# A change to a kernel

A Trainium2 kernel in raw Bass. Each change is traced through the code before it is run; then its result is given, and at the end why.

## The inputs

From the reference program:

~~~python
kernel_name = 'mk_prb_d1_jaxref_r8_eb7d6d'
~~~

The reference program's inputs, by name, type and shape:

~~~text
L0_attn_x: float32 [4, 1024, 128]
L0_attn_norm_g: float32 [128]
L0_attn_norm_b: float32 [128]
L0_attn_qw: float32 [128, 128]
L0_attn_kw: float32 [128, 128]
L0_attn_vw: float32 [128, 128]
L0_attn_ow: float32 [128, 128]
L0_attn_ob: float32 [128]
L0_attn_ffn_norm_g: float32 [128]
L0_attn_ffn_norm_b: float32 [128]
L0_attn_w1: float32 [256, 128]
L0_attn_b1: float32 [256]
L0_attn_w2: float32 [128, 256]
L0_attn_b2: float32 [128]
L0_ffn_wqkv: float32 [2, 128, 1536]
L0_ffn_q_scale: float32 [2, 64]
L0_ffn_k_scale: float32 [2, 64]
L0_ffn_wo: float32 [2, 512, 128]
L0_ffn_ln_g: float32 [2, 128]
L0_ffn_ln_b: float32 [2, 128]
L0_ffn_w1: float32 [2, 128, 682]
L0_ffn_b1: float32 [2, 682]
L0_ffn_w2: float32 [2, 341, 128]
L0_ffn_b2: float32 [2, 128]
~~~

## The kernel

This version passes the check below. Parts that the changes do not touch are left out, as marked.

~~~python
from contextlib import ExitStack
import concourse.bass as bass
import numpy as np
from concourse import mybir
F32 = mybir.dt.float32
BF16 = mybir.dt.bfloat16
ALU = mybir.AluOpType
ACT = mybir.ActivationFunctionType
AX = mybir.AxisListType
P = 128
NB = 4
T = 1024
NT = T // P
D = 128
# ... lines 15 to 18 left out
DEPTH = 2
H, DH = 8, 64
INNER = H * DH
WIN = 64
HID = int(D * 4 * 2 / 3)
CHUNKS = [(0, 128), (128, 128), (256, HID - 256)]
NC = len(CHUNKS)
# ... lines 26 to 32 left out
def constants():
# ... lines 34 to 64 left out
    tab = tab.reshape(NT, P, 4, DH).transpose(1, 0, 2, 3)
    own = (i[:WIN, None] >= i[None, :WIN])
    before = (i[:WIN, None] <= i[None, :WIN])
    first = np.concatenate([own, np.zeros_like(before)], 1)
    even = np.concatenate([own, before], 1)
    odd = np.concatenate([before, own], 1)
# ... lines 71 to 74 left out
def need(eng, sem, value):
    if isinstance(value, int) and value <= 0:
        return
    eng.wait_ge(sem, value)
def program(nc, a, out):
    with ExitStack() as ctx:
        def sb(name, shape, dt=F32):
            return ctx.enter_context(nc.sbuf_tensor(name, shape, dt))
        def sem(name):
            return ctx.enter_context(nc.semaphore(name))
# ... lines 85 to 95 left out
        hidden = sb("hidden", [P, NC * NB * P])
        mask32 = hidden[:, 0:MASK_END]
        mask16 = sb("mask16", [P, MASK_END], BF16)
        tab = sb("tab", [P, NT, 4, DH])
        gain = hidden[:, MASK_END:MASK_END + DEPTH * 2 * DH].rearrange("p (l g d) -> p l g d", l=DEPTH, g=2)
        rope = [sb("rope0", [P, NT, 4, DH]), tab]
        warm = sb("warm", [P, 3])
        half_neg = sb("half_neg", [P, NB * NT])
        wqkv = sb("wqkv", [P, DEPTH, 3 * INNER])
        wo = sb("wo", [P, DEPTH, 4, D])
        w1 = sb("w1", [P, DEPTH, 2 * HID])
        w2 = sb("w2", [P, DEPTH, NC, D])
        b1c = sb("b1c", [P, DEPTH, 2, NC])
# ... lines 109 to 115 stand in the diff
        x = sb("x", [P, NB, NT, D])
        x1T = x[:, :, :, :].rearrange("p b t d -> p b (t d)")
        xnT = sb("xnT", [P, NB, 1 + T])
        x2T = sb("x2T", [P, NB, 1 + T])
        mv = sb("mv", [P, NT, NB, 2])
        vpe = sb("vpe", [P, NT, NB])
        rstd = sb("rstd", [P, NT, NB])
        cbst = [sb("cbst0", [P, NB, 2, 6]), sb("cbst1", [P, NB, NT, 6])]
# ... lines 124 to 129 left out
        gsc = [sb(f"gsc{k}", [P, NB]) for k in range(2)]
        gsh = [sb(f"gsh{k}", [P, NB]) for k in range(2)]
# ... lines 132 to 149 left out
        xr = sb("xr", [P, NB, 1 + P])
# ... lines 151 to 155 left out
        hs = hn
        hnT = sb("hnT", [P, NB * P])
        gg = sb("gg", [P, 2, NB * P])
        hf = hidden[:, :].rearrange("p (k n) -> p k n", k=NC)
        xa = sb("xa", [P, NB, P])
# ... lines 161 to 167 left out
        state = sb("state", [P, NB, BL])
        vx = sb("vx", [P, 2, NBL, P])
        kx = hidden[:, 0:2 * INNER].rearrange("p (u c j n) -> p u c j n", u=2, c=NBL, j=NG)
        qx = prT[:, :, :].rearrange("p h n -> p (h n)").rearrange("p (u c g n) -> p u c g n", u=2, c=NBL, g=NG)
# ... lines 172 to 178 stand in the diff
        xs = sb("xs", [P, NB, D])
        osb = aqkT[:, :, :, :].rearrange("p u g n -> p (u g) n")
        pQK = ctx.enter_context(nc.psum_tensor("pQK", [P, 1024], F32))
        pV = ctx.enter_context(nc.psum_tensor("pV", [P, 512], F32))
        pT = ctx.enter_context(nc.psum_tensor("pT", [P, 1024], F32))
        pS = ctx.enter_context(nc.psum_tensor("pS", [P, 1024], F32))
        pM = ctx.enter_context(nc.psum_tensor("pM", [P, 512], F32))
        ffn_banks = (pT, pS, pT)
        xn_banks = (pM, pV)
# ... lines 188 to 191 left out
        x_ld = [sem(f"x_ld{b}") for b in range(NB)]
        cst_ld, tab_ld, aw_ld, wqkv_ld, w1_ld, w_ld, gain_ld, col_ld = (
            sem(n) for n in ("cst_ld", "tab_ld", "aw_ld", "wqkv_ld", "w1_ld", "w_ld", "gain_ld", "col_ld"))
        memset_done, mask_done = sem("memset_done"), sem("mask_done")
        xst_done, st_done, var_done, rstd_done, xn_done, xnt_mm, xnt_ev, cs_done = (
            sem(n) for n in ("xst_done", "st_done", "var_done", "rstd_done", "xn_done", "xnt_mm", "xnt_ev", "cs_done"))
        awt_mm, awt_ev, be_mm, be_done, w1g_done, rope_done = (
            sem(n) for n in ("awt_mm", "awt_ev", "be_mm", "be_done", "w1g_done", "rope_done"))
        gn = [{n: sem(f"gn{k}_{n}") for n in ("agg", "dve", "mm", "var", "rs", "done")} for k in range(2)]
        LS = {n: sem(n) for n in (
            "carried", "v_kept", "h_ready", "qk_mm", "v_mm", "sq_done", "ss_done", "mul_done", "max_ss", "rn_done", "add_done",
            "qkn_done", "t_mm", "t_ev", "v_ev", "s_mm", "mx_done", "sub_done", "exp_done",
            "pt_mm", "pt_ev", "o_mm", "rec_done", "o_done", "ot_mm", "ot_ev", "wo_mm", "xr_carried", "xr_done", "hs",
            "ln_mm", "ln_bst", "ln_st", "ln_eps", "ln_rs", "hn_done", "hnt_mm", "hnt_ev", "ag_mm", "gelu_done",
            "hf_done", "w2_mm", "x2_done")}
# ... lines 207 to 213 stand in the diff
        def need_apart(eng, sem, value):
            if isinstance(value, int):
                return need(eng, sem, value)
            register = eng.to_reg(value)
            eng.wait_ge(cst_ld, 32)
            eng.wait_ge(sem, register)
        def counted(eng, value):
            return value if isinstance(value, int) else eng.to_reg(value)
        def step_count(step):
            return NT * step[0] + step[1]
        def count(step, b):
# ... lines 225 to 230 stand in the diff
            step = new if k >= 0 else old
            return (step, k % NB, count(step, k % NB)) if step else None
        def run_bodies(eng, body):
            body((0, 0), None, None)
            body((0, 1), (0, 0), None)
            for t in range(2, NT):
                body((0, t), (0, t - 1), (0, t - 2))
            body((1, 0), (0, NT - 1), (0, NT - 2))
            body((1, 1), (1, 0), (0, NT - 1))
            for t in range(2, NT):
                body((1, t), (1, t - 1), (1, t - 2))
            body(None, (1, NT - 1), (1, NT - 2))
            body(None, None, (1, NT - 1))
        @block.sync
        def _(sp):
# ... lines 246 to 252 left out
            for l in range(DEPTH):
                sp.dma_start(wo[:, l, :, :], a["L0_ffn_wo"][l].rearrange("(c p) d -> p c d", p=P)).then_inc(w_ld, 16)
                sp.dma_start(w2[:, l, 0:2, :], a["L0_ffn_w2"][l, 0:2 * P, :].rearrange("(c p) d -> p c d", p=P)).then_inc(w_ld, 16)
                sp.dma_start(w2[0:CHUNKS[2][1], l, 2, :], a["L0_ffn_w2"][l, 2 * P:HID, :]).then_inc(w_ld, 16)
            sp.dma_start(xs[:, :, :], x_steps[0]).then_inc(G["xs"], 16)
            sp.wait_ge(G["osb"], 1)
            sp.dma_start(out_steps[0], osb[:, :, :]).then_inc(G["out"], 16)
            with sp.Fori(1, NT) as t:
                sp.wait_ge(G["out"], 16 * t)
                sp.dma_start(xs[:, :, :], x_steps[t]).then_inc(G["xs"], 16)
# ... lines 263 to 269 stand in the diff
                if is_first(old):
# ... lines 271 to 276 stand in the diff
                return
            if old and k == NB - 1:
                pool_ln(eng, old)
            if new:
                n = count(new, k)
                pool_norm(eng, n, k)
                pool_add(eng, n, k)
                pool_scale(eng, n, k)
        def pool_norm(eng, n, k):
            S = LS
            need_apart(eng, S["ss_done"], n + 1)
# ... lines 288 to 290 left out
        def pool_ln(eng, step):
            S, ct = LS, step_count(step)
            need_apart(eng, S["ln_st"], NB * ct + NB)
            eng.tensor_scalar(lvar[:, :], lmv[:, :, 1], EPS, None, ALU.add).then_inc(S["ln_eps"], 1)
            eng.wait_ge(S["ln_eps"], ct + 1)
            eng.tensor_tensor(lrs[:, :], lvar[:, :], half_neg[:, 0:NB], ALU.pow).then_inc(S["ln_rs"], 1)
        def pool_add(eng, n, k):
            S = LS
            eng.wait_ge(S["mul_done"], 2 * n + 2)
            eng.tensor_tensor(m1[:, k % 2, :], m1[:, k % 2, :], m2[:, :], ALU.add).then_inc(S["add_done"], 1)
        def pool_scale(eng, n, k):
# ... lines 302 to 304 left out
            need(eng, S["t_mm"], 2 * (n - 1))
            eng.tensor_tensor(qkn[:, k % 2, :].rearrange("p (h d) -> p h d", d=DH),
                              m1[:, k % 2, :].rearrange("p (h d) -> p h d", d=DH),
                              rn[:, k % 2, :].unsqueeze(2).broadcast_to([P, 2 * H, DH]),
                              ALU.mult).then_inc(S["qkn_done"], 1)
        def pool_retention_norm(eng, t, b):
            n = 4 * t + b
            need_apart(eng, A["sqq"], 2 * n + 2)
# ... lines 313 to 315 left out
        def pool_retention(eng, t, old):
            last = NB - 1
            n = count((0, t), last)
# ... lines 319 to 329 left out
        def pool_state(eng, t):
            eng.wait_ge(A["y_mm"], 4 * t + 4)
            eng.tensor_tensor(state[:, :, :], state[:, :, :], state_decay.unsqueeze(2).broadcast_to([P, NB, BL]),
                              ALU.mult).then_inc(A["faded"], 1)
            eng.wait_ge(A["faded"], t + 1)
            eng.tensor_tensor(state[:, :, :], state[:, :, :], before[:, :, NBL - 1, :], ALU.add).then_inc(A["state"], 1)
        def pool_mask_qk(eng, t, b):
# ... lines 337 to 339 left out
            need(eng, A["st_mm"], n - 1)
            eng.tensor_tensor(kx[:, b % 2, :, :, :],
                              aqkT[:, b % 2, 1, :].rearrange("p (c n) -> p c n", c=NBL).unsqueeze(2).broadcast_to(shape),
                              place_mask.unsqueeze(1).unsqueeze(3).broadcast_to(shape), ALU.mult).then_inc(A["kx"], 1)
            need(eng, A["y_mm"], n - 1)
            eng.tensor_tensor(qx[:, b % 2, :, :, :],
                              aqkT[:, b % 2, 0, :].rearrange("p (c n) -> p c n", c=NBL).unsqueeze(2).broadcast_to(shape),
                              group_mask.unsqueeze(1).unsqueeze(3).broadcast_to(shape), ALU.mult).then_inc(A["qx"], 1)
        def pool_group_norm(eng, k):
            g = gn[k]
            eng.wait_ge(g["var"], 1)
            eng.tensor_tensor(grs[:, :], gtmp[:, 0, :], half_neg[:, 0:NB], ALU.pow).then_inc(g["rs"], 1)
        @block.gpsimd
        def _(eng):
# ... lines 354 to 364 left out
            eng.memset(xr[:, :, 0:1], 0.0).then_inc(memset_done, 1)
            eng.wait_ge(memset_done, 7 + 4 * NB)
            for half in range(2):
                steps = slice(half * NT // 2, (half + 1) * NT // 2)
                eng.wait_ge(st_done, NB * steps.stop)
                eng.tensor_scalar(vpe[:, steps, :], mv[:, steps, :, 1], EPS, None, ALU.add).then_inc(var_done, 1)
# ... lines 371 to 376 left out
            for l in range(DEPTH):
                for g in range(2):
                    eng.tensor_tensor(rope[l][:, :, g, :], tab[:, :, g, :],
                                      gain[:, l, g, :].unsqueeze(1).broadcast_to([P, NT, DH]),
                                      ALU.mult).then_inc(rope_done, 1)
                    for s in range(2):
                        eng.tensor_tensor(rope[l][:, :, 2 + g, 32 * s:32 * s + 32], tab[:, :, 2 + g, 32 * s:32 * s + 32],
                                          gain[:, l, g, 32 - 32 * s:64 - 32 * s].unsqueeze(1).broadcast_to([P, NT, 32]),
                                          ALU.mult).then_inc(rope_done, 1)
            def body(new, old, ff):
# ... lines 387 to 395 stand in the diff
        def act_load_table(eng, function):
            place = (ACT.Gelu, ACT.Silu, ACT.Exp).index(function)
            eng.activation(warm[:, place:place + 1], half_neg[:, 0:1], function)
        def act_shift(eng, step, b):
            src = xnT if step[0] == 0 else x2T
            need(eng, LS["qk_mm"], count(step, b) - 3)
            for rows, back in ((slice(0, 64), 0), (slice(64, P), 1)):
                eng.activation(hT[rows, b, :], src[rows, b, bass.ds(step[1] * P + 1 - back, P)],
                               ACT.Copy).then_inc(LS["h_ready"], 1)
        def act_slot(eng, new, old, ff, k):
            S = LS
            if new:
                n = count(new, k)
                if k == 0:
                    if new[0] == 1:
                        eng.wait_ge(S["x2_done"], new[1] + 1)
                    act_shift(eng, new, 0)
            if k == NB - 1 and new and new[0] == 0:
                if is_start(new):
                    eng.wait_ge(gn[0]["done"], 1)
# ... lines 416 to 425 left out
            if new:
                if not is_start(new):
                    need(eng, S["o_mm"], n - 3)
# ... lines 429 to 432 left out
                eng.wait_ge(S["v_mm"], n + 1)
                if not is_start(new):
                    eng.wait_ge(S["v_kept"], n - 3)
# ... lines 436 to 443 stand in the diff
                eng.wait_ge(S["pt_mm"], weighted[2] + 1)
                eng.activation(prT[:, :, :], pT[:, :].rearrange("p (h n) -> p h n", h=H), ACT.Copy).then_inc(S["pt_ev"], 1)
            if k > 0:
                act_output(eng, old, k)
            if ff and k == 0:
                eng.wait_ge(S["hnt_mm"], step_count(ff) + 1)
                eng.activation(hnT[:, :], pM[:, :], ACT.Copy).then_inc(S["hnt_ev"], 1)
# ... lines 451 to 454 left out
            if k == 0 and ff:
                act_load_table(eng, ACT.Gelu)
                act_gelu(eng, ff, 0)
            if new:
                eng.wait_ge(S["qk_mm"], n + 1)
                need(eng, S["ss_done"], n)
                eng.activation(sq[:, :], pQK[:, :], ACT.Square).then_inc(S["sq_done"], 1)
            if k == 0:
                if ff:
                    act_gelu(eng, ff, 1)
# ... lines 465 to 471 stand in the diff
                if old and k == NB - 1:
                    act_shift_residual(eng, old)
                if k > 0 and turned:
                    act_exp(eng, b, m)
        def act_retention_in(eng, t):
            need_apart(eng, A["vx_mm"], 4 * t)
            for b in range(NB):
                eng.activation(xa[:, b, :], xnT[:, b, bass.ds(t * P + 1, P)], ACT.Identity, bias=gsh[0][:, b:b + 1],
                               scale=gsc[0][:, b:b + 1]).then_inc(A["xa"], 1)
        def act_shift_residual(eng, step):
            S = LS
            eng.wait_ge(S["xr_done"], count(step, NB - 1) + 1)
            need(eng, S["hnt_mm"], step_count(step))
            eng.activation(hs[0:64, :, :], xr[0:64, :, 1:1 + P], ACT.Copy).then_inc(S["hs"], 1)
            eng.activation(hs[64:P, :, :], xr[64:P, :, 0:P], ACT.Copy).then_inc(S["hs"], 1)
        def act_exp(eng, b, n):
            eng.wait_ge(LS["sub_done"], n + 1)
            eng.activation(pr[:, b % 2, :, :], pr[:, b % 2, :, :], ACT.Exp).then_inc(LS["exp_done"], 1)
        def act_output(eng, step, b):
            if step:
                eng.wait_ge(LS["ot_mm"], count(step, b) + 1)
                bank = pV if b == 0 else pM
                eng.activation(oT[:, :, :], bank[:, :].rearrange("p (c n) -> p c n", c=4), ACT.Copy).then_inc(LS["ot_ev"], 1)
        def act_gelu(eng, step, k):
            S, l, ct, m = LS, step[0], step_count(step), CHUNKS[k][1]
            eng.wait_ge(S["ag_mm"], NC * ct + k + 1)
            if k >= 2:
                eng.wait_ge(S["hf_done"], NC * ct + k - 1)
            eng.activation(gg[0:m, k % 2, :], ffn_banks[k][0:m, 512:1024], ACT.Gelu,
                           bias=b1e[0:m, l, 1, k:k + 1]).then_inc(S["gelu_done"], 1)
        def act_retention_project(eng, t, b):
# ... lines 503 to 505 left out
            need(eng, A["rs"], n - 1)
            for g in range(2):
                need(eng, A["sqq"], 2 * n + g)
                eng.activation(asq[:, :], bank[:, g * P:(g + 1) * P], ACT.Square,
                               accum_out=ass[:, b % 2, g:g + 1]).then_inc(A["sqq"], 1)
            need(eng, A["kv_mm"], n - 1)
# ... lines 512 to 515 left out
        def act_place_values(eng, t, b):
            n = 4 * t + b
            eng.wait_ge(A["vx_mm"], n + 1)
            need(eng, A["y_mm"], n - 1)
# ... lines 520 to 524 left out
        def act_retention(eng, t, old):
            for k in range(NB):
                n = 4 * t + k
                eng.wait_ge(A["t_mm"], n + 1)
                need(eng, A["qx"], n - 1)
                eng.activation(aqkT[:, k % 2, :, :], pM[:, 0:256].rearrange("p (g n) -> p g n", g=2),
                               ACT.Copy).then_inc(A["t_ev"], 1)
                if k == 0:
                    act_exp(eng, 1, count((0, t), 1))
                act_place_values(eng, t, k)
                if k + 2 < NB:
                    act_retention_project(eng, t, k + 2)
                if k == 0 and old:
# ... lines 538 to 543 stand in the diff
                eng.activation(afh[:, j, :], pQK[:, j * 512:(j + 1) * 512], ACT.Silu, bias=c("b1a", j)).then_inc(G["silu"], 1)
        @block.scalar
        def _(eng):
            eng.dma_start(cst[:, :], a["k_cst"]).then_inc(cst_ld, 16)
# ... lines 548 to 555 left out
            for name, arg in (("ng", "norm_g"), ("nb", "norm_b"), ("ob", "ob"), ("fg", "ffn_norm_g"),
                              ("fb", "ffn_norm_b"), ("b2a", "b2")):
                column(name, a["L0_attn_" + arg].rearrange("(p o) -> p o", o=1))
            column("b1a", a["L0_attn_b1"].rearrange("(c p) -> p c", p=P), 2)
            for name, arg in (("lg", "ln_g"), ("lb", "ln_b"), ("b2", "b2")):
# ... lines 561 to 570 left out
            for g in range(2):
                eng.wait_ge(awt_mm, g + 1)
                eng.activation(aT[:, 4 * g:4 * g + 4, :], pT[:, 512 * g:512 * g + 512].rearrange("p (k n) -> p k n", k=4),
                               ACT.Copy).then_inc(awt_ev, 1)
            eng.wait_ge(memset_done, 5)
            with eng.Fori(0, NT // 2) as half:
                for u in range(2):
                    t = 2 * half + u
                    eng.wait_ge(xnt_mm, t + 1)
                    eng.activation(xnT[:, :, bass.ds(t * P + 1, P)], xn_banks[u][:, :].rearrange("p (b n) -> p b n", b=NB),
                                   ACT.Copy).then_inc(xnt_ev, 1)
            eng.wait_ge(memset_done, 7 + 4 * NB)
# ... lines 583 to 589 stand in the diff
                    act_retention(eng, new[1], old)
            run_bodies(eng, body)
        def dve_rotate(eng, step, k, weighted, ff=None, normed=None):
            S, (l, t), n = LS, step, count(step, k)
# ... lines 594 to 597 left out
            def turn(m, src, by, shape, **sizes):
                eng.tensor_tensor(m.rearrange(shape, g=2, h=H, **sizes), src, by, ALU.mult).then_inc(S["mul_done"], 1)
            def turn_cos():
                need(eng, S["add_done"], n - 1)
                need(eng, S["qkn_done"], n - 1)
                turn(m1[:, k % 2, :], qk, cos, "p (g h d) -> p g h d", d=DH)
            def turn_sin():
                need(eng, S["add_done"], n)
                turn(m2[:, :], rot, sin, "p (g h s d) -> p g h s d", s=2, d=32)
            def sum_squares():
                need(eng, S["max_ss"], n - 1)
                eng.tensor_reduce(ss[:, k % 2, :], sq[:, :].rearrange("p (h d) -> p h d", d=DH), AX.X,
                                  ALU.add).then_inc(S["ss_done"], 1)
# ... lines 611 to 642 left out
        def dve_output(eng, n):
# ... lines 644 to 648 left out
            eng.tensor_tensor(o[:, :].rearrange("p (c g d) -> p g c d", g=2, d=DH), po[:, :, :, 0:DH],
                              rec[:, :, :].unsqueeze(3).broadcast_to([P, 2, 4, DH]), ALU.mult).then_inc(S["o_done"], 1)
        def dve_residual(eng, step, b):
            S, (l, t), n = LS, step, count(step, b)
            src = xnT if l == 0 else x2T
            eng.wait_ge(S["wo_mm"], n + 1)
            if not is_start(step):
                eng.wait_ge(S["xr_carried"], step_count(step))
            eng.tensor_tensor(xr[:, b, 1:1 + P], (pV if b == 0 else pM)[:, 0:P], src[:, b, bass.ds(t * P + 1, P)],
                              ALU.add).then_inc(S["xr_done"], 1)
        def dve_slot(eng, new, old, ff, k):
# ... lines 660 to 664 left out
            turned = at(new, old, k - 2)
            if turned:
                dve_scores(eng, turned[1], turned[2])
            if k > 0 and old and not retain:
# ... lines 669 to 676 stand in the diff
                    dve_hidden(eng, ff, 0)
                    dve_hidden(eng, ff, 1)
                dve_hidden(eng, ff, 2)
                if weighted:
                    dve_output(eng, weighted[2])
                dve_ffn_out(eng, ff)
            elif new:
                dve_rotate(eng, new, k, weighted, normed=old)
            elif weighted:
                dve_output(eng, weighted[2])
            if k == 0 and old:
                if ff:
# ... lines 689 to 696 stand in the diff
        def dve_ln(eng, step):
            S, ct = LS, step_count(step)
            eng.wait_ge(S["ln_mm"], ct + 1)
            for b in range(NB):
                eng.bn_stats(lbst[:, b, :], pM[:, b * D:(b + 1) * D]).then_inc(S["ln_bst"], 1)
            need_apart(eng, S["ln_bst"], NB * ct + NB)
            for b in range(NB):
                eng.bn_aggr(lmv[:, b, :], lbst[:, b, :]).then_inc(S["ln_st"], 1)
        def dve_ln_apply(eng, step):
            S, ct = LS, step_count(step)
            eng.wait_ge(S["ln_rs"], ct + 1)
            for b in range(NB):
                eng.tensor_scalar(hn[:, b, :], pM[:, b * D:(b + 1) * D], lmv[:, b, 0:1], lrs[:, b:b + 1],
                                  ALU.subtract, ALU.mult).then_inc(S["hn_done"], 1)
        def dve_hidden(eng, step, k):
            S, l, ct = LS, step[0], step_count(step)
            m, pag = CHUNKS[k][1], ffn_banks[k]
            eng.wait_ge(S["gelu_done"], NC * ct + k + 1)
            eng.scalar_tensor_tensor(out=hf[0:m, k, :], in0=pag[0:m, 0:512], scalar=b1e[0:m, l, 0, k:k + 1],
                                     in1=gg[0:m, k % 2, :], op0=ALU.add, op1=ALU.mult).then_inc(S["hf_done"], 1)
# ... lines 717 to 724 stand in the diff
            eng.wait_ge(A["rs"], n + 1)
            eng.wait_ge(A["v"], n + 1)
            need(eng, A["kv_mm"], n - 1)
            for g, dec in enumerate((decay_q, decay_k)):
                eng.scalar_tensor_tensor(out=aqk[:, b % 2, g, :], in0=qkv_banks[b % 2][:, g * P:(g + 1) * P],
                                         scalar=ars[:, b % 2, g:g + 1], in1=dec, op0=ALU.mult,
                                         op1=ALU.mult).then_inc(A["qk"], 1)
        def dve_retention(eng, t, old):
            eng.wait_ge(LS["qkn_done"], 4 * t + 3)
            for k in range(NB + 1):
                if k > 0:
                    dve_block_scores(eng, t, k - 1)
                if k < NB:
                    n = 4 * t + k
                    eng.wait_ge(A["kv_mm"], n + 1)
                    need(eng, A["state"], t)
                    eng.tensor_tensor(before[:, k, :, :], pS[:, 0:P].rearrange("p (c n) -> p c n", c=NBL),
                                      same_head, ALU.mult).then_inc(A["kvm"], 1)
# ... lines 743 to 746 left out
        def dve_block_scores(eng, t, b):
            n = 4 * t + b
            eng.wait_ge(A["st_mm"], n + 1)
            need(eng, A["y_mm"], n - 1)
            eng.tensor_tensor(sm[:, b % 2, :, :, :],
                              score_bank(b).rearrange("p (c g n) -> p c g n", c=NBL, g=NG),
                              causal.unsqueeze(1).unsqueeze(1).broadcast_to([P, NBL, NG, BL]),
                              ALU.mult).then_inc(A["sm"], 1)
        def dve_retention_out(eng, t):
            eng.wait_ge(A["ow_mm"], t + 1)
            eng.scalar_tensor_tensor(out=x1T[:, :, bass.ds(t * P, P)], in0=pS[:, 0:512].rearrange("p (b n) -> p b n", b=NB),
                                     scalar=c("ob"), in1=xnT[:, :, bass.ds(t * P + 1, P)], op0=ALU.add,
                                     op1=ALU.add).then_inc(A["x1"], 1)
# ... lines 760 to 776 stand in the diff
            eng.tensor_tensor(osb[:, :, :], pM[:, :].rearrange("p (b d) -> p b d", b=NB), xs[:, :, :],
                              ALU.add).then_inc(G["osb"], 1)
        def dve_group_norm(eng, k, gain_col, bias_col):
            dve_group_stats(eng, k)
            dve_group_spread(eng, k)
            dve_group_scale(eng, k, gain_col, bias_col)
        def group_step(eng, k, value, ins):
            ins.then_inc(gn[k]["dve"], 1)
            eng.wait_ge(gn[k]["dve"], value)
        def dve_group_stats(eng, k):
            for b in range(NB):
                eng.bn_aggr(cmv[:, b, :], cbst[k][:, b, :, :]).then_inc(gn[k]["agg"], 1)
            eng.wait_ge(gn[k]["agg"], NB)
            group_step(eng, k, 1, eng.tensor_copy(cst2[:, 0, :], cmv[:, :, 0]))
            group_step(eng, k, 2, eng.tensor_tensor(cst2[:, 1, :], cmv[:, :, 0], cmv[:, :, 0], ALU.mult))
            group_step(eng, k, 3, eng.tensor_tensor(cst2[:, 1, :], cst2[:, 1, :], cmv[:, :, 1], ALU.add))
        def dve_group_spread(eng, k):
            g = gn[k]
            eng.wait_ge(g["mm"], 1)
            group_step(eng, k, 4, eng.tensor_copy(gst[:, :, :], (pM, pV)[k][:, 0:2 * NB].rearrange("p (s b) -> p s b", s=2)))
            group_step(eng, k, 5, eng.tensor_tensor(gtmp[:, 1, :], gst[:, 0, :], gst[:, 0, :], ALU.mult))
            group_step(eng, k, 6, eng.tensor_tensor(gtmp[:, 0, :], gst[:, 1, :], gtmp[:, 1, :], ALU.subtract))
            eng.tensor_scalar(gtmp[:, 0, :], gtmp[:, 0, :], EPS, None, ALU.add).then_inc(g["var"], 1)
        def dve_group_scale(eng, k, gain_col, bias_col):
            g = gn[k]
            eng.wait_ge(g["rs"], 1)
            group_step(eng, k, 7, eng.tensor_scalar(gsc[k][:, :], grs[:, :], gain_col, None, ALU.mult))
            group_step(eng, k, 8, eng.tensor_tensor(gtmp[:, 1, :], gst[:, 0, :], gsc[k][:, :], ALU.mult))
            eng.tensor_scalar(gsh[k][:, :], gtmp[:, 1, :], -1.0, bias_col, ALU.mult, ALU.add).then_inc(g["done"], 1)
            eng.wait_ge(g["done"], 1)
        @block.vector
        def _(eng):
            for b in range(NB):
                eng.wait_ge(x_ld[b], 16)
                with eng.Fori(0, NT // 4) as quad:
# ... lines 812 to 814 left out
            eng.wait_ge(xst_done, NB * NT)
            for t in range(NT):
# ... lines 817 to 821 left out
            def normalize(half):
                for u in range(2):
                    t = 2 * half + u
                    need(eng, xnt_mm, t - 1)
                    for b in range(NB):
                        eng.tensor_scalar(xn[:, u, b, :], x[:, b, t, :], mv[:, t, b, 0:1], rstd[:, t, b:b + 1],
                                          ALU.subtract, ALU.mult).then_inc(xn_done, 1)
            for half in range(NT // 4):
                normalize(half)
            eng.wait_ge(rstd_done, 2)
            with eng.Fori(NT // 4, NT // 2) as half:
                normalize(half)
            eng.wait_ge(rope_done, 6 * DEPTH)
            def input_stats():
                eng.wait_ge(xnt_ev, NT)
                for b in range(NB):
                    for h in range(2):
                        eng.bn_stats(cbst[0][:, b, h, :], xnT[:, b, 1 + h * T // 2:1 + (h + 1) * T // 2]).then_inc(cs_done, 1)
                eng.wait_ge(cs_done, NB * 2)
# ... lines 841 to 846 stand in the diff
                eng.tensor_tensor(b1e[:, :, :, 0:2], pb[:, :, :, 0:2], b1c[:, :, :, 0:2], ALU.add).then_inc(be_done, 1)
                eng.tensor_tensor(b1e[0:last, :, :, 2], pb[0:last, :, :, 2], b1c[0:last, :, :, 2], ALU.add).then_inc(be_done, 1)
            def gain_into_ffn():
                for l in range(DEPTH):
                    eng.tensor_scalar(w1[:, l, :], w1[:, l, :], c("lg", l), None, ALU.mult).then_inc(w1g_done, 1)
            def body(new, old, ff):
                for k in range(NB):
                    if new and is_start(new):
                        if k == 0:
                            input_stats()
# ... lines 857 to 868 stand in the diff
                        gain_into_ffn()
                if new and new[0] == 0:
                    dve_retention(eng, new[1], old)
            run_bodies(eng, body)
        def pe_turn(eng, b, n):
            S = LS
            eng.wait_ge(S["qkn_done"], n + 1)
            need(eng, S["t_ev"], 2 * n)
            need(eng, S["pt_ev"], n - 1)
# ... lines 878 to 881 left out
        def pe_scores(eng, step, b, n):
# ... lines 883 to 886 left out
            need(eng, S["sub_done"], subtracted)
            need(eng, S["o_done"], weighed)
            if b == 2:
                eng.wait_ge(A["x1"], step[1] + 1 if step[0] == 0 else NT)
# ... lines 891 to 910 left out
        def pe_turn_weights(eng, b, n, turned):
            S = LS
            eng.wait_ge(S["exp_done"], n + 1)
            need(eng, S["pt_ev"], n)
# ... lines 915 to 919 left out
        def pe_values(eng, b, n, turned):
# ... lines 921 to 925 left out
            need(eng, S["o_done"], n)
# ... lines 927 to 934 left out
        def pe_turn_output(eng, n, bank=pM):
            S = LS
            eng.wait_ge(S["o_done"], n + 1)
            need(eng, S["xr_done"], n)
            for j in range(4):
                mm = eng.transpose(bank[:, j * P:(j + 1) * P], o[:, j * P:(j + 1) * P], ident)
            mm.then_inc(S["ot_mm"], 1)
        def pe_wo(eng, l, n, bank=pM):
            eng.wait_ge(LS["ot_ev"], n + 1)
            for j in range(4):
                mm = eng.matmul(bank[:, 0:P], wo[:, l, j, :], oT[:, j, :], start=(j == 0), stop=(j == 3))
            mm.then_inc(LS["wo_mm"], 1)
# ... lines 947 to 952 stand in the diff
                pe_turn(eng, turned[1], turned[2])
            if k == 0 and old and old[0] == 0:
                pe_retention_out(eng, old[1])
            if new:
                l, n = new[0], count(new, k)
                eng.wait_ge(S["h_ready"], 2 * n + 2)
# ... lines 959 to 981 stand in the diff
                pe_turn_weights(eng, weighted[1], weighted[2], turned)
            if k == 0 and ff:
                ct = step_count(ff)
                eng.wait_ge(S["hn_done"], NB * ct + NB)
# ... lines 986 to 1000 stand in the diff
                mm.then_inc(S["qk_mm"], 1)
            if k == NB - 1 and new and new[0] == 0:
                eng.wait_ge(S["pt_ev"], 4 * new[1] + 1)
                pe_retention_project(eng, new[1], 1)
            if k == 0:
                if ff:
                    pe_hidden(eng, ff, (0, 1), turned, weighted)
                if old:
# ... lines 1009 to 1014 stand in the diff
            if k > 0 and old:
                pe_wo(eng, old[0], count(old, k))
            if weighted and not (k == 0 and ff):
                pe_values(eng, weighted[1], weighted[2], turned)
# ... lines 1019 to 1035 stand in the diff
            if k == NB - 1 and old and not (new and new[0] == 0):
                pe_ln(eng, old)
        def pe_ln(eng, step):
            S = LS
            eng.wait_ge(S["hs"], 2 * step_count(step) + 2)
            for b in range(NB):
                mm = eng.transpose(pM[:, b * P:(b + 1) * P], hs[:, b, :], ident)
            mm.then_inc(S["ln_mm"], 1)
        def pe_hidden(eng, step, chunks, turned, weighted):
            S, l, ct = LS, step[0], step_count(step)
            for k in chunks:
# ... lines 1047 to 1052 left out
                    eng.wait_ge(S["sub_done"], turned[2] + 1)
                if k == 2:
                    eng.wait_ge(S["hf_done"], NC * ct + 1)
                for s in range(2):
# ... lines 1057 to 1069 stand in the diff
            if b == 0:
                eng.wait_ge(A["xa"], 4 * t + 4)
                eng.wait_ge(LS["v_ev"], 2 * (4 * t + 4))
            need(eng, A["qk"], 2 * (n - 1))
            eng.matmul(qkv_banks[b % 2][:, 0:3 * P], xa[:, b, :], aT[:, 0:3, :], start=True,
                       stop=True).then_inc(A["qkv_mm"], 1)
        def pe_retention(eng, t, old):
            eng.wait_ge(LS["pt_ev"], 4 * t + 1)
            if old:
                eng.wait_ge(LS["xr_done"], count(old, NB - 1) + 1)
            for k in range(NB + 1):
                if k < NB:
                    n = 4 * t + k
                    eng.wait_ge(A["qk"], 2 * n + 2)
                    need(eng, A["t_ev"], n)
                    for g in range(2):
                        mm = eng.transpose(pM[:, g * P:(g + 1) * P], aqk[:, k % 2, g, :], ident)
# ... lines 1087 to 1099 left out
        def pe_block_values(eng, t, b):
            need(eng, A["vx"], 4 * t + b)
            for c_ in range(NBL):
                for j in range(NG):
                    mm = eng.matmul(pT[BL * j:BL * j + BL, c_ * BL:(c_ + 1) * BL], xa[:, b, c_ * BL:(c_ + 1) * BL],
                                    value_weights[:, :, j, :], start=True, stop=True)
            mm.then_inc(A["vx_mm"], 1)
        def pe_block_sums(eng, t, b):
            if b == 0:
                eng.wait_ge(LS["o_done"], 4 * t + 1)
            need(eng, A["kvm"], 4 * t + b)
# ... lines 1111 to 1115 left out
        def pe_block_output(eng, t, b):
            n = 4 * t + b
            need(eng, A["state"], t)
# ... lines 1119 to 1123 left out
            for c_ in range(1, NBL):
                for g in range(NG):
                    rows, col0 = slice(BL * g, BL * g + BL), b * P + c_ * BL
                    eng.matmul(pY[rows, col0:col0 + BL], before[:, b, c_ - 1, :], qx[:, b % 2, c_, g, :], start=False,
# ... lines 1128 to 1136 left out
        def pe_block_scores(eng, t, b):
# ... lines 1138 to 1142 left out
            need(eng, A["sm"], n - 1)
# ... lines 1144 to 1147 left out
        def pe_retention_out(eng, t):
            eng.wait_ge(A["yt"], t + 1)
            eng.matmul(pS[:, 0:512], aT[:, 3, :], ayT[:, :], start=True, stop=True).then_inc(A["ow_mm"], 1)
        def pe_group_norm(eng, k):
            eng.wait_ge(gn[k]["dve"], 3)
            eng.matmul((pM, pV)[k][:, 0:2 * NB], group_avg, cst2[:, :, :], start=True, stop=True).then_inc(gn[k]["mm"], 1)
        @block.tensor
        def _(eng):
# ... lines 1156 to 1161 left out
            def transpose_normalized(half):
                for u in range(2):
                    t = 2 * half + u
                    eng.wait_ge(xn_done, 4 * t + 4)
                    need(eng, xnt_ev, t - 1)
# ... lines 1167 to 1170 left out
            with eng.Fori(1, NT // 2) as half:
                transpose_normalized(half)
            def bias_through_w1():
                eng.wait_ge(w1_ld, 16 * DEPTH)
                eng.wait_ge(col_ld, 16 * (10 + 8))
                for l in range(DEPTH):
                    for s in range(2):
                        for k, (lo, m) in enumerate(CHUNKS):
                            place = (l * 2 + s) * NC + k
                            mm = eng.matmul(pM[0:m, place:place + 1], w1[:, l, s * HID + lo:s * HID + lo + m], c("lb", l),
# ... lines 1181 to 1184 left out
            eng.wait_ge(xnt_ev, NT)
            eng.wait_ge(mask_done, 1)
            eng.wait_ge(memset_done, 7 + 4 * NB)
            def body(new, old, ff):
                for k in range(NB):
# ... lines 1190 to 1196 stand in the diff
                if new and new[0] == 0:
                    if is_start(new):
                        eng.wait_ge(w1g_done, DEPTH)
# ... lines 1200 to 1218 left out
~~~

## The check

Each version is built for the chip and then run in the instruction-level simulator with its race detector on. The run must end, and the outputs must be finite and agree with the reference within bounds. A version can fail by a data race, a semaphore race, a deadlock, NaN or inf, wrong values, a read of memory that it has not written, or a refusal by the build. The simulator fills memory that was never written with NaN and refuses most reads of bytes that still belong to an earlier tile.

## Change 1, to the kernel above

~~~diff
--- before.py
+++ after.py
@@ -109,7 +109,7 @@
         b1e = sb("b1e", [P, DEPTH, 2, NC])
         col = sb("col", [P, 16])
         COLS = {"ng": 0, "nb": 1, "ob": 2, "fg": 3, "fb": 4, "b1a": 5, "b2a": 7,
-                "lg": 8, "lb": 10, "b2": 12}
+                "lg": 8, "lb": 10, "b2": 12, "b2sum": 14}
         def c(name, k=0):
             return col[:, COLS[name] + k:COLS[name] + k + 1]
         aT = sb("aT", [P, 8, P])
@@ -172,7 +172,6 @@
         sm = m1[:, 0, :].rearrange("p (u c g n) -> p u c g n", u=2, c=NBL, g=NG)
         before = sb("before", [P, NB, NBL, BL])
         ayT = gg[:, 0, :]
-        att = before[:, :, :, :].rearrange("p b c n -> p b (c n)")
         afh = avm[:, :, :, :].rearrange("p u c n -> p u (c n)")
         value_weights = aT[:, 2, :].rearrange("p (g h d) -> p g h d", g=NG, h=NG)
         fin = aqk[:, :, :, :].rearrange("p u g n -> p (u g) n")
@@ -207,7 +206,7 @@
         A = {n: sem(f"a_{n}") for n in (
             "xa", "qkv_mm", "sqq", "v", "floor", "rs", "qk", "t_mm", "t_ev", "vx_mm", "vx", "kx", "qx", "st_mm", "sm",
             "kv_mm", "kvm", "y_mm", "yt", "faded", "state", "ow_mm", "x1", "cs")}
-        G = {n: sem(f"g_{n}") for n in ("xa", "w1_mm", "silu", "w2_mm", "att", "fin", "fin_mm", "xs", "osb", "out")}
+        G = {n: sem(f"g_{n}") for n in ("xa", "w1_mm", "silu", "blend", "fin_mm", "xs", "osb", "out")}
         x_steps = a["L0_attn_x"].rearrange("b (t p) d -> t p b d", p=P)
         out_steps = out.rearrange("b (t p) d -> t p b d", p=P)
         block = ctx.enter_context(nc.Block())
@@ -225,6 +224,10 @@
             return NB * step_count(step) + b
         def is_first(step):
             return isinstance(step[1], int) and step[1] == 0
+        def block_tile(ff):
+            if ff == (0, NT - 1):
+                return 0
+            return ff[1] + 1 if ff and ff[0] == 1 and ff[1] + 1 < NT else None
         def is_start(step):
             return step[0] == 0 and is_first(step)
         def at(new, old, k):
@@ -263,7 +266,7 @@
                 sp.wait_ge(G["osb"], t + 1)
                 sp.dma_start(out_steps[t], osb[:, :, :]).then_inc(G["out"], 16)
             sp.wait_ge(G["out"], 16 * NT)
-        def pool_slot(eng, new, old, k):
+        def pool_slot(eng, new, old, ff, k):
             S = LS
             if old and k == 0 and not is_start(old):
                 need_apart(eng, S["hs"], 2 * step_count(old))
@@ -271,6 +274,10 @@
                     eng.memset(xr[:, :, 0:1], 0.0).then_inc(S["xr_carried"], 1)
                 else:
                     eng.tensor_copy(xr[:, :, 0:1], xr[:, :, P:P + 1]).then_inc(S["xr_carried"], 1)
+            if k == 0 and ff and ff[0] == 1:
+                need_apart(eng, S["hs"], 2 * step_count(ff) + 2)
+                eng.tensor_tensor(xr[:, :, 1:1 + P], xr[:, :, 1:1 + P], x1T[:, :, bass.ds(ff[1] * P, P)],
+                                  ALU.add).then_inc(G["blend"], 1)
             retain = k == NB - 1 and new and new[0] == 0
             if retain:
                 pool_retention_norm(eng, new[1], 0)
@@ -387,9 +394,9 @@
                 for k in range(NB):
                     if k == 1 and new and is_start(new):
                         pool_group_norm(eng, 0)
-                    if new == (1, 1) and k == 1:
+                    if new == (1, 0) and k == NB - 1:
                         pool_group_norm(eng, 1)
-                    pool_slot(eng, new, old, k)
+                    pool_slot(eng, new, old, ff, k)
                 if new and new[0] == 0:
                     pool_retention(eng, new[1], old)
             run_bodies(eng, body)
@@ -436,8 +443,8 @@
                 values = pV[:, :].rearrange("p (h d) -> p h d", h=H)
                 eng.activation(vown[k][:, :, 0:DH], values, ACT.Copy).then_inc(S["v_ev"], 1)
                 eng.activation(vmix[k][0:64, :, 0:DH], values[0:64], ACT.Copy).then_inc(S["v_ev"], 1)
-            if ff and ff[0] == 1 and k == 1:
-                act_block_ffn(eng, ff[1])
+            if k == 1 and block_tile(ff) is not None:
+                act_block_ffn(eng, block_tile(ff))
                 act_load_table(eng, ACT.Exp)
             weighted = at(new, old, k - 3)
             if weighted:
@@ -465,7 +472,11 @@
                 act_output(eng, old, 0)
                 if ff:
                     act_gelu(eng, ff, 2)
-                    act_load_table(eng, ACT.Silu if ff[0] == 1 else ACT.Exp)
+                if block_tile(ff) is not None:
+                    act_load_table(eng, ACT.Silu)
+                    act_block_in(eng, block_tile(ff))
+                elif ff and old:
+                    act_load_table(eng, ACT.Exp)
             if k == NB - 1 and new and new[0] == 0:
                 act_retention_project(eng, new[1], 1)
             else:
@@ -538,6 +549,12 @@
                     act_shift_residual(eng, old)
             eng.wait_ge(A["y_mm"], 4 * t + 4)
             eng.activation(ayT, pY, ACT.Copy).then_inc(A["yt"], 1)
+        def act_block_in(eng, t):
+            eng.wait_ge(gn[1]["done"], 1)
+            need(eng, G["w1_mm"], 2 * t)
+            for b in range(NB):
+                eng.activation(xa[:, b, :], x1T[:, b, bass.ds(t * P, P)], ACT.Identity, bias=gsh[1][:, b:b + 1],
+                               scale=gsc[1][:, b:b + 1]).then_inc(G["xa"], 1)
         def act_block_ffn(eng, t):
             for j in range(2):
                 eng.wait_ge(G["w1_mm"], 2 * t + j + 1)
@@ -583,7 +600,7 @@
             def body(new, old, ff):
                 for k in range(NB):
                     if k == NB - 1 and new and is_start(new):
-                        eng.wait_ge(be_done, 2)
+                        eng.wait_ge(be_done, 3)
                         eng.wait_ge(col_ld, 16 * 18)
                     act_slot(eng, new, old, ff, k)
                 if new and new[0] == 0:
@@ -669,8 +686,6 @@
                 dve_residual(eng, old, k)
             weighted = at(new, old, k - 3)
             if k == 0 and ff:
-                if ff[0] == 1:
-                    dve_block_in(eng, ff[1])
                 if new:
                     dve_rotate(eng, new, 0, None, ff)
                 else:
@@ -689,8 +704,6 @@
                     eng.wait_ge(LS["x2_done"], step_count(ff) + 1)
                 dve_residual(eng, old, 0)
             if ff and ff[0] == 1 and k == 1:
-                dve_block_out(eng, ff[1])
-            if ff and ff[0] == 1 and k == 2:
                 dve_final(eng, ff[1])
             if old and not new and k == NB - 1:
                 dve_ln(eng, old)
@@ -717,8 +730,11 @@
         def dve_ffn_out(eng, step):
             S, (l, t), ct = LS, step, step_count(step)
             eng.wait_ge(S["w2_mm"], ct + 1)
+            if l == 1:
+                eng.wait_ge(G["blend"], t + 1)
             dst = x2T[:, :, bass.ds(t * P + 1, P)] if l == 0 else fin[:, :, :]
-            eng.scalar_tensor_tensor(out=dst, in0=pM[:, :].rearrange("p (b n) -> p b n", b=NB), scalar=c("b2", l),
+            bias = c("b2") if l == 0 else c("b2sum")
+            eng.scalar_tensor_tensor(out=dst, in0=pM[:, :].rearrange("p (b n) -> p b n", b=NB), scalar=bias,
                                      in1=xr[:, :, 1:1 + P], op0=ALU.add, op1=ALU.add).then_inc(S["x2_done"], 1)
         def dve_retention_qk(eng, t, b):
             n = 4 * t + b
@@ -760,17 +776,6 @@
             eng.wait_ge(A["x1"], t + 1)
             for b in range(NB):
                 eng.bn_stats(cbst[1][:, b, t, :], x1T[:, b, bass.ds(t * P, P)]).then_inc(A["cs"], 1)
-        def dve_block_in(eng, t):
-            for b in range(NB):
-                eng.tensor_scalar(xa[:, b, :], x1T[:, b, bass.ds(t * P, P)], gsc[1][:, b:b + 1], gsh[1][:, b:b + 1],
-                                  ALU.mult, ALU.add).then_inc(G["xa"], 1)
-        def dve_block_out(eng, t):
-            eng.wait_ge(G["w2_mm"], t + 1)
-            eng.scalar_tensor_tensor(out=att[:, :, :], in0=pM[:, :].rearrange("p (b n) -> p b n", b=NB), scalar=c("b2a"),
-                                     in1=x1T[:, :, bass.ds(t * P, P)], op0=ALU.add, op1=ALU.add).then_inc(G["att"], 1)
-            eng.wait_ge(LS["x2_done"], NT + t + 1)
-            eng.wait_ge(G["att"], t + 1)
-            eng.tensor_tensor(fin[:, :, :], fin[:, :, :], att[:, :, :], ALU.add).then_inc(G["fin"], 1)
         def dve_final(eng, t):
             eng.wait_ge(G["fin_mm"], t + 1)
             eng.wait_ge(G["xs"], 16 * t + 16)
@@ -841,6 +846,7 @@
             def bias_into_ffn():
                 eng.wait_ge(w1_ld, 16 * DEPTH)
                 eng.wait_ge(col_ld, 16 * (10 + 8))
+                eng.tensor_tensor(c("b2sum"), c("b2", 1), c("b2a"), ALU.add).then_inc(be_done, 1)
                 eng.wait_ge(be_mm, 1)
                 pb = pM[:, 0:2 * DEPTH * NC].rearrange("p (l s k) -> p l s k", l=DEPTH, s=2)
                 last = HID - 256
@@ -857,12 +863,12 @@
                         if k == 1:
                             bias_into_ffn()
                             dve_group_norm(eng, 0, c("ng"), c("nb"))
-                    if new == (1, 0) and k == 2:
+                    if new == (1, 0) and k == 1:
                         eng.wait_ge(A["cs"], NB * NT)
                         dve_group_stats(eng, 1)
+                    if new == (1, 0) and k == NB - 1:
+                        dve_group_spread(eng, 1)
                     if new == (1, 1) and k == 0:
-                        dve_group_spread(eng, 1)
-                    if new == (1, 1) and k == 2:
                         dve_group_scale(eng, 1, c("fg"), c("fb"))
                     dve_slot(eng, new, old, ff, k)
                     if k == 2 and new and is_start(new):
@@ -947,6 +953,7 @@
         def pe_slot(eng, new, old, ff, k):
             S = LS
             block_ffn = ff and ff[0] == 1
+            block = block_tile(ff) if k == 1 else None
             turned = at(new, old, k - 2)
             weighted = at(new, old, k - 3)
             if turned:
@@ -959,23 +966,15 @@
                 need(eng, S["v_ev"], 2 * n)
                 if k == 1 and old:
                     eng.wait_ge(S["xr_done"], count(old, 0) + 1)
-                if new == (1, 1) and k == 0:
+                if new == (1, 0) and k == NB - 1:
                     eng.wait_ge(gn[1]["dve"], 4)
                 eng.matmul(pV[:, :], hT[:, k, :], wqkv[:, l, 1024:1536], start=True, stop=True).then_inc(S["v_mm"], 1)
-            if k == 1 and block_ffn:
+            if block is not None:
                 need(eng, S["mul_done"], 2 * n if new else 0)
-                eng.wait_ge(G["xa"], 4 * ff[1] + 4)
+                eng.wait_ge(G["xa"], 4 * block + 4)
                 for j in range(2):
                     eng.matmul(pQK[:, j * 512:(j + 1) * 512], aT[:, 4 + j, :], xa[:, :, :], start=True,
                                stop=True).then_inc(G["w1_mm"], 1)
-            if k > 0 and old:
-                if k == 1 and ff:
-                    eng.wait_ge(S["x2_done"], step_count(ff) + 1)
-                if k == 2 and block_ffn:
-                    eng.wait_ge(G["att"], ff[1] + 1)
-                if k == 3 and block_ffn:
-                    eng.wait_ge(G["osb"], ff[1] + 1)
-                pe_turn_output(eng, count(old, k))
             if turned:
                 pe_scores(eng, *turned)
             if weighted:
@@ -986,15 +985,21 @@
                 for b in range(NB):
                     mm = eng.transpose(pM[:, b * P:(b + 1) * P], hn[:, b, :], ident)
                 mm.then_inc(S["hnt_mm"], 1)
+            if k > 0 and old:
+                if k == 1 and ff:
+                    eng.wait_ge(S["x2_done"], step_count(ff) + 1)
+                if k == 2 and block_ffn:
+                    eng.wait_ge(G["osb"], ff[1] + 1)
+                pe_turn_output(eng, count(old, k))
             if k == NB - 1 and new and new[0] == 0:
                 pe_retention_project(eng, new[1], 0)
-            if new == (1, 0) and k == NB - 1:
+            if new == (1, 0) and k == 2:
                 eng.wait_ge(S["v_ev"], 2 * n + 2)
                 pe_group_norm(eng, 1)
             if new:
                 need(eng, S["mul_done"], 2 * n)
-                if k == 1 and block_ffn:
-                    eng.wait_ge(G["silu"], 2 * ff[1] + 2)
+                if block is not None:
+                    eng.wait_ge(G["silu"], 2 * block + 2)
                 for g in range(2):
                     mm = eng.matmul(pQK[:, g * 512:(g + 1) * 512], hT[:, k, :], wqkv[:, l, g * 512:(g + 1) * 512],
                                     start=True, stop=True)
@@ -1009,6 +1014,8 @@
                     if new:
                         eng.wait_ge(S["v_ev"], 2 * n + 2)
                     pe_turn_output(eng, count(old, 0), pV)
+                if block_ffn:
+                    pe_block_out(eng, ff[1])
                 if ff:
                     pe_hidden(eng, ff, (2,), turned, weighted)
                     pe_ffn_out(eng, ff, lambda: weighted and pe_values(eng, weighted[1], weighted[2], turned))
@@ -1019,17 +1026,9 @@
             if k == 0 and old:
                 pe_wo(eng, old[0], count(old, 0), pV)
             if k == 1 and block_ffn:
-                eng.wait_ge(G["silu"], 2 * ff[1] + 2)
                 eng.wait_ge(S["x2_done"], NT + ff[1] + 1)
                 if old:
                     eng.wait_ge(S["xr_done"], count(old, 1) + 1)
-                for j in range(2):
-                    mm = eng.matmul(pM[:, :], aT[:, 6 + j, :], afh[:, j, :], start=(j == 0), stop=(j == 1))
-                mm.then_inc(G["w2_mm"], 1)
-            if k == 2 and block_ffn:
-                eng.wait_ge(G["fin"], ff[1] + 1)
-                if old:
-                    eng.wait_ge(S["xr_done"], count(old, 2) + 1)
                 for b in range(NB):
                     mm = eng.transpose(pM[:, b * P:(b + 1) * P], fin[:, b, :], ident)
                 mm.then_inc(G["fin_mm"], 1)
@@ -1057,13 +1056,17 @@
                     mm = eng.matmul(ffn_banks[k][0:m, s * 512:(s + 1) * 512], w1[:, l, s * HID + lo:s * HID + lo + m],
                                     hnT[:, :], start=True, stop=True)
                 mm.then_inc(S["ag_mm"], 1)
+        def pe_block_out(eng, t):
+            eng.wait_ge(G["silu"], 2 * t + 2)
+            for j in range(2):
+                eng.matmul(pM[:, :], aT[:, 6 + j, :], afh[:, j, :], start=(j == 0), stop=False)
         def pe_ffn_out(eng, step, other):
             S, l, ct = LS, step[0], step_count(step)
             for k, (lo, m) in enumerate(CHUNKS):
                 if k == NC - 1:
                     other()
                 eng.wait_ge(S["hf_done"], NC * ct + k + 1)
-                mm = eng.matmul(pM[:, :], w2[0:m, l, k, :], hf[0:m, k, :], start=(k == 0), stop=(k == NC - 1))
+                mm = eng.matmul(pM[:, :], w2[0:m, l, k, :], hf[0:m, k, :], start=(k == 0 and l == 0), stop=(k == NC - 1))
             mm.then_inc(S["w2_mm"], 1)
         def pe_retention_project(eng, t, b):
             n = 4 * t + b
@@ -1190,7 +1193,7 @@
                     if new and is_start(new) and k == 1:
                         bias_through_w1()
                     if new and is_start(new) and k == 2:
-                        eng.wait_ge(be_done, 2)
+                        eng.wait_ge(be_done, 3)
                         pe_group_norm(eng, 0)
                         eng.wait_ge(w_ld, 16 * (1 + 3 * DEPTH))
                     pe_slot(eng, new, old, ff, k)
~~~

### Trace

1. The hunks in order.
- COLS gains `"b2sum": 14`, column 14 of `col` [P,16].
- `att`, a view of `before`, is removed.
- G loses w2_mm, att and fin, and gains blend.
- `block_tile(ff)` is new.
- Pool: blends `x1T` into `xr`; gn1's pow moves to (1,0) k=3.
- ACT: `act_block_ffn` runs one tile ahead; `act_block_in` (xa, ACT) is new; table loads change; `be_done` goes to 3.
- DVE: `dve_block_in` and `dve_block_out` are removed; final moves to k=1; ffn_out uses `b2sum` and waits for blend; `b2sum` is computed; gn1 stages move earlier.
- PE: `w1` runs for the block tile; `pe_turn_output` comes after scores and weights; gn1's matmul moves to k=2; `pe_block_out` opens the pM group; fin transposes at k=1; `be_done` 3.

2. `b2sum`. Column 14 follows b2 at 12 and 13, inside 16. The add sits after `wait_ge(col_ld, 16 * (10 + 8))`. ACT waits for the same total of 18, so b2 and b2a are loaded. Increments of be_done are now three, all on DVE, and both waiters ask for 3. No waiter sits ahead of the DVE work it needs: the first add needs only loads, the others be_mm from PE k=1, and PE waits at k=2. Is the later DVE read ordered after this write on the same engine? ACT waits be_done 3 before its first gelu, and DVE waits gelu_done before any ffn_out. This closes.

3. `block_tile`. ff=(0,7) gives 0; (1,0) gives 1; (1,3) gives 4; (1,6) gives 7; (1,7) and None give None. Tiles 0..7 occur once each. Tests use `is not None`, so tile 0 is not lost. Body (None,(1,7),(1,6)) handles tile 7.

4. `act_block_in`. In body ((1,1),(1,0),(0,7)) k=0 ACT waits gn1 done. DVE issues the scale at k=0 before its slot, waiting rs from Pool at (1,0) k=3, which waits var from DVE's spread at (1,0) k=3, which waits mm from PE at (1,0) k=2. Each is earlier in program order, so this chain has no cycle.
Overwrite of xa: for t=0, PE's last layer-0 readers finish by vx_mm 32, which `act_place_values` waited on this same ACT queue. For tile 1, `need(w1_mm, 2)` covers tile 0; tile 7 needs 14, met by seven tiles. x1T reads follow gn1 done, itself after cs 32, after x1. gsc is waited on DVE by group step 7 before done. Per-partition bias and scale on an ACTIVATE are legal.

5. gn1 order. Stats at (1,0) k=1 wait cs 32. Are tile 7's stats issued by then? The stats sit in the same function as the x1 write. The call site is left out, but `pe_scores` with b=2 and old (0,7) at PE slot 0 waits `A["x1"]` 8, and DVE's scores for that tile need those matmuls in its own slot 0. So x1, with the stats following, must already precede k=1.
PE at k=2 waits `v_ev` 2n+2, so ACT has drained pV, and waits dve 3. The next pV write is V at k=3, which waits dve 4, after the gst copy. Other k=1..3 turn and wo outputs use pM. DVE reaches the spread after finishing slot 2, which needs only PE and ACT work of slot 2 and Pool work up to k=1. There is no cycle.

6. The w1 matmuls into pQK at k=1: `mul_done` 2n for new; with new None, `pe_turn` for old b=3 just before waits qkn_done, which follows the multiplies. Silu reads pQK, then QK waits `silu` 2*block+2. With new None nothing later writes pQK.

7. afh. Silu of tile 0 overwrites avm after ACT waited `y_mm` 32 in the last retention. Silu of tile t+1 at k=1 waits w1_mm from matmuls issued after `pe_block_out(t)` at k=0. The Trainium skill states that MATMULs start and complete in program order, so the afh reads are over.

8. The pM group. At k=0, ff=(1,t): `pe_block_out` waits silu 2t+2, produced in the preceding body, and writes pM with start at j=0. The earlier pM content is transposed hn; `pe_hidden(0,1)`, issued before, reads hnT, which ACT copied from pM. The exact wait is in left-out lines, unchanged, and hnT cannot be consumed without it. `pe_turn_output(old,0)` uses pV. Then w2 chunks add with start False for l=1, the same 512 columns and 128 partitions; the last has stop. Hidden chunk 2 goes to pT. Does `other()` touch pM? It already ran inside the open w2 group in the passing kernel, so its start flag would have destroyed sums there as well. For l=0, start stays on k=0. The page titled "PSUM — Partial Sum Buffer" in the Trainium skill says a group's first matmul clears the bits and the rest accumulate, which matches.

9. Blend. Pool at k=0 waits hs 2*ct(ff)+2: for (1,0) it is 18, for (1,7) 32, both raised at slot 3 of the preceding body. The xr values come from DVE and are ordered through xr_done then hs; x1T was written and waited before. DVE's ffn_out waits blend t+1, and the overwrite by `dve_residual(old,0)` comes after its x2_done wait. The last body still calls `pool_slot` with ff, so blend reaches 8.
Is the carried column spoiled? With old=(1,1), ff=(1,0) the copy of column P comes first, then blend overwrites column P with no semaphore between. This is a read followed by a write on one engine and the same partitions. The Trainium skill says each Q7 core finishes its share of one instruction before starting the next, and the hazard it names concerns a different core's partitions. Here every partition stays in its own core, so the carried value is unblended. How the detector treats such a pair is not printed; some risk stays.

10. The sum: block matmul + w2 + b2[1] + b2a + xr + x1T, equal to former fin + att.

11. PE reorder. At slot k>0, scores and weights now precede `pe_turn_output(old,k)`. Its o_done comes from values issued in slot k-1. ACT waits pt_mm before ot_mm in a slot, matching the new order; DVE does scores before the residual, also matching. No cycle.
pM in a block body: ffn_out reads at 0, x2_done guards turn at 1, residual 1 (xr_done) guards the fin transposes, DVE final reads, osb guards turn at 2. DVE's final sits after rotate with its output, whose values PE issues before fin_mm. Slot 3 needs no osb wait beyond slot 2's. When old is None no turn follows.

12. fin: written at slot 0, transposed at slot 1 after x2_done NT+t+1; DVE waited fin_mm before the next write. The osb counts of 8 still match the sync loop.

13. Weighing: no certain fault appears. The riskiest access is Pool's in-place blend of xr; its producer side is closed by the hs wait and its consumer side by `eng.wait_ge(G["blend"], t + 1)`. The remaining doubt is the unsemaphored Pool copy-then-write on column P, which would show as a data race. The forecast is a pass.

Verdict before the run: it passes the check (chance of passing: 84 in 100).

### Result

The version failed with a data race.

~~~text
RaceCondition: Single-core race (core 0)
WRITE(xr) without proper synchronization with prior op READ(xr) which is Pool instruction #377, but this WRITE is only synchronized with Pool instructions through #375.
Prior Instruction I-909 :  PL TensorCopy wait:S[hs]>=18 out=[dt.float32@xr_set:[[516, 128], [129, 4]]] in=[dt.float32@xr_set+128:[[516, 128], [129, 4]]]  update:S[xr_carried]++1
Current Instruction I-911 :  PL TensorTensor wait:S[hs]>=18 out=[dt.float32@xr_set+1:[[516, 128], [129, 4], [1, 128]]] in=[dt.float32@xr_set+1:[[516, 128], [129, 4], [1, 128]], dt.float32@x_set:[[4096, 128], [1024, 4], [1, 128]]] op=AluOpType.add  update:S[g_blend]++1
~~~

## Trying a fix

Steps 9 and 13 located this pair: I-909 reads column P of `xr`, and blend I-911 overwrites it. Both wait only `hs` 18, so Pool is synchronized through #375, not read #377. The repair must make the blend wait for `xr_carried` to reach `step_count(old)`, here 9.

~~~diff
--- before.py
+++ after.py
@@ -277,4 +277,6 @@
             if k == 0 and ff and ff[0] == 1:
                 need_apart(eng, S["hs"], 2 * step_count(ff) + 2)
+                if old:
+                    need_apart(eng, S["xr_carried"], step_count(old))
                 eng.tensor_tensor(xr[:, :, 1:1 + P], xr[:, :, 1:1 + P], x1T[:, :, bass.ds(ff[1] * P, P)],
                                   ALU.add).then_inc(G["blend"], 1)
~~~

Pool raises `xr_carried` once for each `old` after the start, so its count is exactly `step_count(old)` when the blend waits: 9 to 15. The copy precedes the wait on the same queue, so no deadlock arises. With `old` None there is no copy in that body, and `hs` 32 already follows the earlier one. No memory or semaphore is added. The remaining risk is a second fault hidden by this early stop, in the reordered PSUM work or left-out lines. Chance of passing: 83 in 100.

The patched version passed the check.

The run confirms that the wait on `xr_carried` clears the reported pair and that no later fault stops the check; the patched version was not run on a chip. The patch cures the fault for the check by ordering the blend after the copy. The cost is one Pool wait in the seven bodies that have both a blend and a copy: the blend can no longer start before that copy completes. No part of the change is given up.

## Why change 1 failed

The deciding rule is that this checker does not take Pool queue order as completion order: this Pool write over bytes that an earlier Pool instruction reads needed a wait or an explicit drain that covers that read. The message states it through what the write is synchronised with.

`hs` is raised by ACT and was already met before the copy, so it carries nothing about the copy's end. Before the change, the next writer of these columns was `dve_residual`, behind `eng.wait_ge(S["xr_carried"], step_count(step))`. The new blend came in ahead of it.

On a chip the result is likely unharmed (not run), as both operands start at partition 0 and the same core serves both instructions.

On a chip. Only the checker objects to this; by the code and the pages no harm to the result on a chip follows (not run).

The trace in hindsight. The forecast of a pass in step 13 was wrong, and it rests on what step 9 left open. Step 9 found the exact pair, "the copy of column P comes first, then blend overwrites column P with no semaphore between", and then answered it only with the map of cores to partitions. That argument speaks for the chip's data and does not decide the race detector. Step 9 itself said that the detector's treatment of such a pair was not printed, and step 13 left the pair as a doubt under a forecast of a pass.

The printed code pointed the other way. The copy already raises `xr_carried` for a later writer to wait on, while the new writer takes no count from it. Pool also waits on its own counts elsewhere, as in `eng.wait_ge(A["faded"], t + 1)` between two writes of `state`.

The counts 18 and 32 in step 9 are correct.

To carry over. When a new Pool instruction overwrites bytes that an earlier Pool instruction reads, look for an explicit drain between the two or a wait that covers the end of that read, for example on the reader's own completion semaphore or on a count that is raised only after it; same-core partitions may protect the chip's data but did not satisfy this race detector.
